# Two graph attention layers over 212,500 edges with normalised node updates

A Trainium2 kernel in raw Bass, and a series of changes to it. Each change is traced through the code, then its result is given.

The kernel runs two attention layers over 416 chunks of 512 edges, each followed by a phase over the nodes. In each edge phase the gpsimd queue gathers source rows, the sync queue loads a 64-node window at each chunk's base, and the tensor, scalar and vector queues form weights and add a per-window sum into `acc`. The second edge phase, `edges1`, keeps a running maximum per destination in `third` and rescales `acc` when that maximum rises. Each queue runs a Fori loop of unrolled chunks followed by a peeled last turn. Buffers rotate over 2, 4, 8 or 16 slots, and counting semaphores order the engines, with thresholds computed from the chunk number.

## The inputs

The reference program's inputs, by name, type and shape:

~~~text
x: float32 [12500, 128]
src: int32 [212500]
dst: int32 [212500]
edge_attr_128: float32 [212500, 128]
L0_gnn_WQ: float32 [128, 128]
L0_gnn_WK: float32 [128, 128]
L0_gnn_WV: float32 [128, 128]
L0_gnn_WE: float32 [128, 128]
L0_gnn_bn_gamma: float32 [128]
L0_gnn_bn_beta: float32 [128]
L1_gnn_W: float32 [128, 128]
L1_gnn_att_src: float32 [128]
L1_gnn_att_dst: float32 [128]
L1_gnn_bias_gat: float32 [128]
L1_gnn_W1: float32 [128, 128]
L1_gnn_b1: float32 [128]
L1_gnn_g1: float32 [128]
L1_gnn_be1: float32 [128]
L1_gnn_W2: float32 [128, 128]
L1_gnn_b2: float32 [128]
L1_gnn_g2: float32 [128]
L1_gnn_be2: float32 [128]
~~~

## The kernel

This version passes the check below. Parts that the changes do not touch are left out, as marked.

~~~python
from contextlib import ExitStack
import concourse.bass as bass
from concourse import mybir
F32 = mybir.dt.float32
I32 = mybir.dt.int32
ALU = mybir.AluOpType
ACT = mybir.ActivationFunctionType
AX = mybir.AxisListType.X
P = 128
D = 128
H = 8
DH = D // H
N = 12500
E = 212500
G = 512
NG = -(-N // G)
NP = NG * G
T = G // P
CE = 512
K = CE // P
U, V = 8, 16
B = 8
STAGES = 3
NC = -(-(-(-E // CE)) // V) * V
CR = 104
CJ = NC // CR
W = 64
SG = N // NG
ROW1 = 132
LAST = E - (NC - 1) * CE
FAR_ROW = 32
SHIFTS = N // W + 1
FAR = 1.0e6
MASKED = -1.0e30
NORM_EPS = 1e-5
PIECES = ((0, 3), (3, 12), (12, NG))
XK_PIECES = ((0, 2), (2, 6), (6, 11), (11, 18), (18, NG))
LEAD = 2
DMA_LEAD = 16
ATTN_EPS = 1e-6
SM_EPS = 1e-16
SLOPE = 0.2
CLIP = 5.0
# ... lines 44 to 53 left out
def alone(eng, passed):
    eng.sem_inc(passed, 1)
def lead(eng, sems, by):
    for sem in sems:
        eng.sem_inc(sem, by)
def counted(nc, ctx, m, name):
    m["used"].append(ctx.enter_context(nc.semaphore(name)))
    return m["used"][-1]
# ... lines 62 to 74 left out
def over_chunks(eng, body, last, slots):
    turns = last // slots - 1
    with eng.Fori(0, turns) as turn:
        for u in range(slots):
            body(turn * slots + u, u, False)
    for c in range(turns * slots, last):
        body(c, c % slots, True)
# ... lines 82 to 93 left out
                windows(c)
            windows(NC - 1)
def window_base(nc, eng, m, c, j):
    base = eng.value_load(m["base_row"][0:1, bass.ds(c, 1)], min_val=0, max_val=N - 1)
    return nc.s_assert_within(base + j * W, 0, N - 1, skip_runtime_bounds_check_because="j*64 is at most the chunk's "
                              "largest destination less base[c]")
def base_registers(eng, ctx, n, name):
    return [ctx.enter_context(eng.register(name=f"{name}{i}")) for i in range(n)]
def load_bases(eng, m, regs, c):
    eng.load(regs, m["base_row"][0:1, bass.ds(c, len(regs))])
def known_base(nc, eng, reg):
    return nc.s_assert_within(eng.snap(reg), 0, N - 1, skip_runtime_bounds_check_because="a chunk's base is one of its destinations")
def at(i, n):
    return bass.ds(i * n, n)
def row(ap, i):
    entry = ap[bass.ds(i, 1)]
    return entry.rearrange("a p k d -> p (a k) d") if len(ap.shape) == 4 else entry.rearrange("a p k -> p (a k)")
def before(i, slot, each, slots):
    return (i - slot) * (each // slots)
def landed(i, slot, each, slots):
    return before(i, slot, each, slots) + each
def build(nc, xt, xk, src_cols, dst_rows, dst_cols, edges, weights, vectors, out):
    with ExitStack() as ctx:
        def sb(name, shape, dt=F32):
            return ctx.enter_context(nc.sbuf_tensor(name, shape, dt))
        def dram(name, shape, dt=F32):
            return nc.dram_tensor(name, shape, dt, kind="Internal").ap()
# ... lines 121 to 141 left out
        m["passed"] = ctx.enter_context(nc.semaphore("passed"))
        m["rows_in"] = [ctx.enter_context(nc.semaphore(f"rows_in{i}")) for i in range(V)]
# ... lines 144 to 151 left out
def edges0(nc, m, xk, src_cols, dst_rows, dst_cols, edges, weights, vectors):
    with ExitStack() as ctx:
        sem = lambda name: counted(nc, ctx, m, name)
        sb = lambda name, shape, dt=F32: ctx.enter_context(nc.sbuf_tensor(name, shape, dt))
        ps = lambda name, shape: ctx.enter_context(nc.psum_tensor(name, shape, F32))
# ... lines 157 to 197 left out
        ps_hott = ps("ps_hott", [P, 2, CE])
        ps_pair = ps("ps_pair", [P, 2, 2, CE])
        ps_eh = ps_pair[:, 0].rearrange("p b (k d) -> p b k d", d=D)
        ps_q = ps_pair[:, 1].rearrange("p b (k d) -> p b k d", d=D)
        ps_sum = ps("ps_sum", [P, 2, CE // 2])
        ps_iota = ps("ps_iota", [P, CE])[:, 0:W]
        regs = ctx.enter_context(ExitStack())
        block = ctx.enter_context(nc.Block())
        @block.sync
        def _(sp):
            sp.dma_start(rows_i, dst_rows.rearrange("(p j) e -> p j e", j=CJ)).then_inc(rows_in, 16)
            sp.dma_start(cols_i, dst_cols).then_inc(cols_in, 16)
            def load_src(first, i):
                sp.dma_start(idx[:, i], src_cols[:, bass.ds(first, B * K)]).then_inc(src_in[i], 16)
            def load_edges(c, u):
                sp.dma_start(eat[:, u % 4], edges[bass.ds(c, 1)].rearrange("a d e -> d (a e)")).then_inc(edge_in[u % 4], 16)
            bases = base_registers(sp, regs, V, "sp0_base")
            def load_window(u, j):
                base = known_base(nc, sp, bases[j])
                sp.dma_start(qw[:, u % 4], m["q_table"][bass.ds(base, W), :]).then_inc(window_in[u % 4], 16)
            load_src(0, 0)
            load_src(B * K, 1)
            sp.wait_ge(base_ready, 1)
            sp.dma_start(m["base_table"].rearrange("(p j) -> p j", j=CJ), base_i[0:CR, :]).then_inc(base_stored, 16)
            sp.dma_start(m["far_table"].rearrange("(p j) -> p j", j=CJ), far_i[0:CR, :]).then_inc(base_stored, 16)
# ... lines 223 to 227 left out
            sp.wait_ge(base_stored, 32)
            sp.dma_start(m["base_row"][0:1, 0:NC], m["base_table"].unsqueeze(0)).then_inc(base_back, 16)
            sp.dma_start(m["base_row"][FAR_ROW:FAR_ROW + 1, 0:NC], m["far_table"].unsqueeze(0)).then_inc(base_back, 16)
            sp.dma_start(base_all_i[:], m["base_table"].partition_broadcast(P)).then_inc(base_back, 16)
            for g in range(6, NG):
                store_kv(g)
            for u in range(4):
                load_edges(u, u)
            for g in range(NG):
                sp.wait_ge(taken, 2 * NG + g + 1)
                sp.dma_start(q_rows[g], q_out[:, g % 2].rearrange("p k d -> p (k d)")).then_inc(q_stored[g % 2], 16)
            sp.wait_ge(base_back, 48)
            for s in range(2):
                sp.wait_ge(q_stored[s], 16 * ((NG + 1 - s) // 2))
            load_bases(sp, m, bases[0:4], 0)
            for u in range(4):
                load_window(u, u)
            def body(c, v, peeled):
                if v == 0:
                    load_bases(sp, m, bases[0:V - 4] if peeled else bases, c + 4)
                sp.wait_ge(spread, c + 1 + LEAD)
                if not (peeled and c + 4 >= NC):
                    load_edges(c + 4, v)
                    load_window(v, v)
                if v % B == 5 and not (peeled and c + 11 >= NC):
                    sp.wait_ge(kv_in[7], landed(c, v % U, 16 * K, U))
                    load_src((c - v) * K + (v // B + 2) * (B * K), v // B)
            over_chunks(sp, body, NC, V)
        @block.gpsimd
        def _(pool):
            nc.gpsimd.memset(m["ident"][:], 0.0).then_inc(ident_zero, 1)
            pool.wait_ge(ident_zero, 1)
            nc.gpsimd.affine_select(out=m["ident"][:], in_=m["ident"][:], compare_op=ALU.not_equal, fill=1.0,
                                    base=0, pattern=[[-1, P]], channel_multiplier=1).then_inc(made, 1)
            nc.gpsimd.iota(m["iota"][:], pattern=[[1, W]], base=0, channel_multiplier=0,
                           allow_small_or_imprecise_dtypes=True).then_inc(made, 1)
            nc.gpsimd.iota(m["shifts"][:], pattern=[[W, SHIFTS]], base=0, channel_multiplier=0,
                           allow_small_or_imprecise_dtypes=True).then_inc(made, 1)
            nc.gpsimd.memset(m["power"][:], -0.5).then_inc(made, 1)
            pool.wait_ge(scratch_free, 1)
            nc.gpsimd.memset(acc[:, 0], 0.0).then_inc(clear, 1)
            def gather(c, v, last=False):
                u, i = v % U, v // B
                if u == 0:
                    pool.wait_ge(src_in[i], landed(c, v, 16, V))
                alone(pool, m["passed"])
                for k in range(-(-LAST // P) if last else K):
# ... lines 275 to 282 left out
            def body(c, v, peeled):
                pool.wait_ge(summed, c + 1 + LEAD)
                gather(c + U, (v + U) % V, peeled and c + U == NC - 1)
# ... lines 286 to 289 left out
        def _(pe):
# ... lines 291 to 303 left out
            for g in range(NG):
                pe.wait_ge(taken, 2 * NG - 2 + g // 2 * 2 if g < 4 else 2 * NG + g - 3)
                for k in range(T):
                    mm = nc.tensor.matmul(ps_pair[:, 1 - g % 4 // 2, g % 2, at(k, D)], nodes_x[:, g, k], m["w"][:, WQ], start=True, stop=True)
# ... lines 308 to 310 left out
            def turn(c, u):
# ... lines 312 to 316 left out
                mm.then_inc(turned, 1)
            def spread_out(c, u, first=False):
                b = u % 2
                pe.wait_ge(edge_in[u % 4], landed(c, u % 4, 16, 4))
                if not first:
                    pe.wait_ge(gated, c - 1 + LEAD)
                for k in range(K):
                    nc.tensor.matmul(ps_eh[:, b, k], eat[:, u % 4, at(k, P)], m["w"][:, WE], start=True, stop=True)
                pe.wait_ge(window_in[u % 4], landed(c, u % 4, 16, 4))
                pe.wait_ge(copied, c + 1 + LEAD)
                for k in range(K):
# ... lines 328 to 341 left out
            def body(c, u, peeled):
                if not (peeled and c + 2 >= NC):
                    turn(c + 2, (u + 2) % U)
                if not (peeled and c + 1 >= NC):
                    spread_out(c + 1, (u + 1) % U)
                sum_up(c, u)
            over_chunks(pe, body, NC, U)
        @block.scalar
        def _(act):
# ... lines 351 to 362 left out
            for g in range(NG):
# ... lines 364 to 366 left out
                nc.scalar.activation(q_out[:, g % 2].rearrange("p k d -> p (k d)"), ps_pair[:, 1 - g % 4 // 2, g % 2],
                                     ACT.Identity, scale=DH ** -0.5).then_inc(taken, 1)
            def copy_out(c, u, first=False):
                b = u % 2
                act.wait_ge(turned, c + 1)
                if not first:
                    act.wait_ge(spread, c - 1 + LEAD)
                nc.scalar.copy(hott[:, b], ps_hott[0:W, b]).then_inc(copied, 1)
            def weigh(c, u, first=False):
                b = u % 2
                act.wait_ge(scored, c + 1)
                if not first:
                    act.wait_ge(summed, c - 1 + LEAD)
                nc.scalar.activation(pex[:, b].rearrange("p k (h d) -> p (k h) d", d=DH),
                                     score[:, b].unsqueeze(2).to_broadcast([P, K * H, DH]), ACT.Exp).then_inc(weighed, 1)
            copy_out(0, 0, True)
            copy_out(1, 1, True)
            weigh(0, 0, True)
            def body(c, u, peeled):
                if not (peeled and c + 2 >= NC):
                    copy_out(c + 2, (u + 2) % U)
                if not (peeled and c + 1 >= NC):
                    weigh(c + 1, (u + 1) % U)
            over_chunks(act, body, NC, U)
        @block.vector
        def _(dve):
# ... lines 393 to 422 left out
            def attend(c, u):
# ... lines 424 to 426 left out
                dve.wait_ge(spread, c + 1 + LEAD)
                dve.wait_ge(kv_in[u], landed(c, u, 16 * K, U) - short)
                nc.vector.tensor_tensor(prod[:].rearrange("p (k d) -> p k d", d=D), ps_q[:, b],
                                        kv[:, u, :, 0:D], ALU.mult).then_inc(mult, 1)
                dve.wait_ge(mult, c * 2 + 1)
                nc.vector.tensor_tensor(prod[:], prod[:], flat(ps_eh[:, b]), ALU.mult).then_inc(gated, 1)
                dve.wait_ge(gated, c + 1 + LEAD)
                nc.vector.tensor_reduce(score[:, b], prod[:].rearrange("p (h d) -> p h d", d=DH), AX,
                                        ALU.add).then_inc(mult, 1)
                dve.wait_ge(mult, c * 2 + 2)
                nc.vector.tensor_scalar(score[:, b], score[:, b], CLIP, -CLIP, ALU.min, ALU.max).then_inc(scored, 1)
            def value(c, u):
                b = u % 2
                dve.wait_ge(weighed, c + 1)
                values = kv[:, u, :, D:2 * D]
                nc.vector.tensor_tensor(values, values, pex[:, b], ALU.mult).then_inc(valued, 1)
            bases = base_registers(dve, regs, U, "dve0_base")
            def add_up(c, u):
                b = u % 2
                window = acc[:, 0:2, bass.ds(known_base(nc, dve, bases[u]), W)]
                dve.wait_ge(summed, c + 1 + LEAD)
                dve.wait_ge(added, c + LEAD)
                nc.vector.tensor_tensor(window, window, ps_sum[:, b, 0:2 * W].rearrange("p (a w) -> p a w", w=W),
                                        ALU.add).then_inc(added, 1)
            one_hot(0, 0)
            one_hot(1, 1)
            one_hot(2, 2)
            dve.wait_ge(projected, 3 * NG)
            nc.vector.memset(acc[:, 1], ATTN_EPS).then_inc(clear, 1)
            attend(0, 0)
            value(0, 0)
            dve.wait_ge(clear, 2)
            def body(c, u, peeled):
                if u == 0:
                    load_bases(dve, m, bases, c)
                if not (peeled and c + 3 >= NC):
                    one_hot(c + 3, (u + 3) % U)
                if not (peeled and c + 1 >= NC):
                    attend(c + 1, (u + 1) % U)
                add_up(c, u)
                if not (peeled and c + 1 >= NC):
                    value(c + 1, (u + 1) % U)
            over_chunks(dve, body, NC, U)
def far_windows0(nc, m, src_cols, edges):
    with ExitStack() as ctx:
        sem = lambda name: counted(nc, ctx, m, name)
        sb = lambda name, shape, dt=F32: ctx.enter_context(nc.sbuf_tensor(name, shape, dt))
        ps = lambda name, shape: ctx.enter_context(nc.psum_tensor(name, shape, F32))
# ... lines 475 to 490 left out
        def _(sp):
            def body(c, j, visit):
                sp.dma_start(idx[:], src_cols[:, at(c, K)]).then_inc(src_in, 16)
                base = window_base(nc, sp, m, c, j)
                sp.dma_start(qw[:], m["q_table"][bass.ds(base, W), :]).then_inc(edge_in, 16)
                sp.dma_start(eat[:], edges[bass.ds(c, 1)].rearrange("a d e -> d (a e)")).then_inc(edge_in, 16)
                sp.wait_ge(added, visit)
            over_far_windows(sp, m, body)
        @block.gpsimd
        def _(pool):
            def body(c, j, visit):
                pool.wait_ge(src_in, visit * 16)
                alone(pool, m["passed"])
                for k in range(K):
                    nc.gpsimd.indirect_dma_start(
                        out=kv[:, k], out_offset=None, in_=m["kv_table"],
                        in_offset=bass.IndirectOffsetOnAxis(ap=idx[:, k:k + 1], axis=0)).then_inc(kv_in, 16)
            over_far_windows(pool, m, body)
# ... lines 509 to 533 left out
        def _(act):
            def body(c, j, visit):
                act.wait_ge(turned, visit)
                nc.scalar.copy(hott[:], ps_hott[0:W, :]).then_inc(copied, 1)
                act.wait_ge(scored, visit)
                nc.scalar.activation(pex[:].rearrange("p k (h d) -> p (k h) d", d=DH),
                                     score[:].unsqueeze(2).to_broadcast([P, K * H, DH]), ACT.Exp).then_inc(weighed, 1)
            over_far_windows(act, m, body)
        @block.vector
# ... lines 543 to 583 left out
def nodes0(nc, m, xt):
    with ExitStack() as ctx:
        sem = lambda name: counted(nc, ctx, m, name)
        sb = lambda name, shape, dt=F32: ctx.enter_context(nc.sbuf_tensor(name, shape, dt))
        ps = lambda name, shape: ctx.enter_context(nc.psum_tensor(name, shape, F32))
# ... lines 589 to 635 left out
        def _(sp):
            sp.dma_start(m["den_rows"], acc[0:P:DH, 1, :]).then_inc(den_out, 16)
            for piece, (first, end) in enumerate(PIECES):
                sp.dma_start(third[:, first * G:end * G], xt[:, first * G:end * G]).then_inc(xt_in[piece], 16)
            sp.wait_ge(den_out, 16)
            sp.dma_start(den[:], m["den_rows"].rearrange("h (a n) -> (h a) n", a=P // H)).then_inc(den_in, 16)
            sp.wait_ge(inverted, 1)
            sp.dma_start(m["inv_rows"].rearrange("h (a n) -> (h a) n", a=P // H), den[:]).then_inc(inv_out, 16)
            sp.wait_ge(inv_out, 16)
            inverse_back(sp, range(0, H, 2))
            lead(sp, [*x1t_out, *row_out], DMA_LEAD)
            def body(g, s):
                sp.wait_ge(x1t_ready, g + 1)
                sp.dma_start(m["x1t_table"][:, at(g, G)], x1t[:, s]).then_inc(x1t_out[s], 16)
                sp.wait_ge(row_ready, g + 1 + LEAD)
                sp.dma_start(row(table, g), xl[:, s]).then_inc(row_out[s], 16)
                sp.dma_start(m["ad_row"][at(g, G)].unsqueeze(0), ad[:, s]).then_inc(row_out[s], 16)
            over_groups(sp, body)
            for s in range(2):
                sp.wait_ge(x1t_out[s], 16 * ((NG + 1 - s) // 2) + DMA_LEAD)
                sp.wait_ge(row_out[s], 32 * ((NG + 1 - s) // 2) + DMA_LEAD)
        @block.gpsimd
        def _(pool):
            for piece, (first, end) in enumerate(PIECES):
                pool.wait_ge(xt_in[piece], 16)
                with pool.Fori(first, end) as g:
                    pool.wait_ge(divided, g + 1)
                    nc.gpsimd.tensor_tensor(acc[:, 0, at(g, G)], acc[:, 0, at(g, G)], third[:, at(g, G)],
                                            ALU.add).then_inc(h_ready, 1)
            pool.wait_ge(bn_var, 1)
            one_over_deviation(nc, dev[:], mv[:, 1:2], m["power"][:, 0:1]).then_inc(bn_dev, 1)
            pool.wait_ge(scale_ready, 1)
            nc.gpsimd.memset(acc[:, 1], 1.0).then_inc(ones_set, 1)
            with pool.Fori(0, NG) as g:
                pool.wait_ge(ln_var, g + 1)
                one_over_deviation(nc, lrs[:], lmv[:, :, 1], m["power"][:]).then_inc(ln_dev, 1)
            pool.wait_ge(ones_set, 1)
# ... lines 673 to 703 left out
            def body(g, s):
                multiply(g, s)
                if exists(g + 3):
                    turn_y(g + 3, 1 - s)
                if exists(g + 1):
                    turn_x1(g + 1)
# ... lines 710 to 741 left out
            def body(g, s):
                keep_x1t(g, s)
                if exists(g + 1):
                    layer_norm(g + 1, 1 - s)
                if exists(g + 4):
                    batch_norm(g + 4, s)
                rows_out(g, s)
            over_groups_ahead(act, body)
        @block.vector
        def _(dve):
# ... lines 752 to 754 left out
            def divide(g):
                part = acc[:, 0, at(g, G)]
                nc.vector.tensor_tensor(part, part, acc[:, 1, at(g, G)], ALU.mult).then_inc(divided, 1)
            def slice_stats(g):
                dve.wait_ge(h_ready, g + 1)
# ... lines 760 to 783 left out
            def add_x(g, s):
                dve.wait_ge(hn_ready, g + 1)
                nc.vector.tensor_tensor(y[:, s], hn[:, s], third[:, at(g, G)], ALU.add).then_inc(y_ready, 1)
            def node_moments(g, s):
                dve.wait_ge(y_turned, g + 1)
                moments(nc, Steps(dve, ln_step, g * 2).ordered, lambda: alone(dve, m["passed"]), ps_y[:, s], lst, lmv).then_inc(ln_var, 1)
            def statistics(g, s):
                dve.wait_ge(ln_dev, g + 1)
                nc.vector.tensor_copy(lsc[:, s], lrs[:])
                nc.vector.scalar_tensor_tensor(lsh[:, s], lmv[:, :, 0], -1.0, lrs[:], ALU.mult,
                                               ALU.mult).then_inc(ln_ready, 1)
            def take(g):
                dve.wait_ge(logit_made, g + 1)
# ... lines 797 to 800 left out
                dve.wait_ge(taken, 2 * g + 2 + LEAD)
                nc.vector.scalar_tensor_tensor(third[:, at(g, G)], logit[:], SLOPE, logit[:], ALU.mult, ALU.max).then_inc(kept, 1)
            add_x(0, 0)
            add_x(1, 1)
# ... lines 805 to 808 left out
            def body(g, s):
                if exists(g + 1):
                    statistics(g + 1, 1 - s)
                if exists(g + 3):
                    add_x(g + 3, 1 - s)
                if exists(g + 2):
                    node_moments(g + 2, s)
                take(g)
            over_groups_ahead(dve, body)
            dve.wait_ge(kept, NG + LEAD)
def edges1(nc, m, src_cols):
    with ExitStack() as ctx:
        sem = lambda name: ctx.enter_context(nc.semaphore(name))
        sb = lambda name, shape, dt=F32: ctx.enter_context(nc.sbuf_tensor(name, shape, dt))
        ps = lambda name, shape: ctx.enter_context(nc.psum_tensor(name, shape, F32))
        src_in = [sem(f"src1_in{i}") for i in range(2)]
        ad_in = [sem(f"ad_in{u}") for u in range(U)]
        xl_in = m["rows_in"]
        past = [16 * K * (NC // U) - (16 * (K - 1) if u == U - 1 else 0) if u < U else 0 for u in range(V)]
        summed_logit, leaky, off_ready, masked = sem("summed_logit"), sem("leaky"), sem("off_ready"), sem("masked")
        largest, turned, column = sem("largest"), sem("max_turned"), sem("max_column")
        spread, max_step, shifted = sem("max_spread"), sem("max_step"), sem("shifted")
        weighed, summed, rescaled, added, set_up = sem("weighed1"), sem("summed1"), sem("rescaled"), sem("added1"), sem("set_up")
        max_written, slots_summed = sem("max_written"), sem("slots_summed")
        idx = sb("idx1", [P, 2, B * K], I32)
        adw = sb("adw", [P, U, W])
        xg = sb("xg", [P, V, K, ROW1])
        ones = m["w"][:, WQ]
        raw = sb("raw", [P, 4, K, W])
        off = sb("off", [P, K, W])
        top = sb("top", [P, 2, W])
        col = sb("col", [W, 2])
        newm = sb("newm", [P, 2, W])
        drop = sb("drop", [P, 2, W])
        pw = sb("pw", [P, 2, K, W])
        pws = sb("pws", [P, 2, W])
        ps_lg = ps("ps_lg", [P, 4, G])
        lg, fade = ps_lg[:, :, 0:K * W].rearrange("p b (k w) -> p b k w", w=W), ps_lg[:, :, K * W:(K + 1) * W]
        ps_tops = ps("ps_tops", [P, 2, G])
        ps_top, ps_max = ps_tops[:, :, 0:P], ps_tops[:, :, P:P + W]
        ps_sum = ps("ps_sum1", [P, 2, CE // 2])
        ps_iota = ps("ps_iota1", [P, G])[:, 0:W]
        regs = ctx.enter_context(ExitStack())
        block = ctx.enter_context(nc.Block())
        acc, third = m["acc"], m["third"]
        @block.sync
        def _(sp):
            def load_src(first, i):
                sp.dma_start(idx[:, i], src_cols[:, bass.ds(first, B * K)]).then_inc(src_in[i], 16)
            bases = base_registers(sp, regs, U, "sp1_base")
            def load_window(u):
                base = known_base(nc, sp, bases[u])
                sp.dma_start(adw[:, u], m["ad_row"][bass.ds(base, W)].partition_broadcast(P)).then_inc(ad_in[u], 16)
            load_src(0, 0)
            load_src(B * K, 1)
            load_bases(sp, m, bases, 0)
            for u in range(U):
                load_window(u)
            def body(c, u, peeled):
                if u % U == 0 and not (peeled and c + U >= NC):
                    load_bases(sp, m, bases, c + U)
                sp.wait_ge(largest, c + 1)
                if not (peeled and c + U >= NC):
                    load_window(u % U)
                if u % B == 0 and not (peeled and c + 2 * B >= NC):
                    sp.wait_ge(xl_in[u + B - 1], landed(c, u, 16 * K, V) + past[u + B - 1])
                    load_src((c - u) * K + (u // B + 2) * (B * K), u // B)
            over_chunks(sp, body, NC, V)
            for finished in m["used"]:
                sp.sem_clear(finished)
        @block.gpsimd
        def _(pool):
            def gather(c, u, last=False):
                if u % B == 0:
                    pool.wait_ge(src_in[u // B], landed(c, u, 16, V))
                alone(pool, m["passed"])
                for k in range(-(-LAST // P) if last else K):
                    nc.gpsimd.indirect_dma_start(
                        out=xg[:, u, k], out_offset=None, in_=m["xl_table"],
                        in_offset=bass.IndirectOffsetOnAxis(ap=idx[:, u // B, u % B * K + k:u % B * K + k + 1],
                                                            axis=0)).then_inc(xl_in[u], 16)
            for u in range(V):
                gather(u, u)
            def body(c, u, peeled):
                pool.wait_ge(summed, c + 1 + LEAD)
                gather(c + V, u, peeled and c + V == NC - 1)
            over_chunks(pool, body, NC - V, V)
        @block.tensor
        def _(pe):
# ... lines 898 to 902 left out
            def spread_max(c, u):
                pe.wait_ge(column, c + 1)
                nc.tensor.matmul(ps_max[:, u % 2, 0:W], col[:, u % 2:u % 2 + 1].to_broadcast([W, P]),
                                 m["ident"][0:W, 0:W], start=True, stop=True).then_inc(spread, 1)
            def sum_up(c, u):
                b = u % 2
                pe.wait_ge(slots_summed, c + 1)
                for k in range(K):
                    nc.tensor.matmul(ps_sum[:, b, 0:W], xg[:, u, k, 0:D], pw[:, b, k], start=(k == 0), stop=(k == K - 1))
                nc.tensor.matmul(ps_sum[:, b, W:2 * W], ones, pws[:, b], start=True, stop=True).then_inc(summed, 1)
            for c in range(3):
                turn_top(c, c)
# ... lines 915 to 917 left out
            def body(c, u, peeled):
                if not (peeled and c + 3 >= NC):
                    spread_max(c + 3, (u + 3) % V)
                if not (peeled and c + 4 >= NC):
                    turn_top(c + 4, (u + 4) % V)
                if not (peeled and c + 1 >= NC):
                    sum_up(c + 1, (u + 1) % V)
            over_chunks(pe, body, NC, V)
        @block.scalar
        def _(act):
            lead(act, [weighed], LEAD)
            bases = base_registers(act, regs, V + 2, "act1_base")
            def weigh(c, u, j, first=False):
                b = u % 2
                base = known_base(nc, act, bases[j])
                act.wait_ge(shifted, c + 1)
                if not first:
                    act.wait_ge(summed, c - 1 + LEAD)
                nc.scalar.copy(third[:, bass.ds(base, W)], newm[:, b]).then_inc(max_written, 1)
                nc.scalar.activation(fade[:, u % 4], drop[:, b], ACT.Exp)
                nc.scalar.activation(pw[:, b], lg[:, u % 4], ACT.Exp).then_inc(weighed, 1)
            def logits(c, u, first=False):
                if not first:
                    act.wait_ge(weighed, c - 3 + LEAD)
                act.wait_ge(ad_in[u % U], landed(c, u % U, 16, U))
                short = 16 * (K - -(-LAST // P)) if isinstance(c, int) and c == NC - 1 else 0
                act.wait_ge(xl_in[u], landed(c, u, 16 * K, V) + past[u] - short)
                for k in range(K):
                    last = nc.scalar.activation(raw[:, u % 4, k], adw[:, u % U], ACT.Identity, bias=xg[:, u, k, D:D + 1])
                last.then_inc(summed_logit, 1)
            for c in range(4):
                logits(c, c, True)
            load_bases(act, m, bases[0:2], 0)
            weigh(0, 0, 0, True)
            weigh(1, 1, 1, True)
            logits(4, 4)
            def body(c, u, peeled):
                if u == 0:
                    load_bases(act, m, bases[0:V] if peeled else bases, c)
                if not (peeled and c + 2 >= NC):
                    weigh(c + 2, (u + 2) % V, u + 2)
                if not (peeled and c + 5 >= NC):
                    logits(c + 5, (u + 5) % V)
            over_chunks(act, body, NC, V)
        @block.vector
        def _(dve):
            nc.vector.memset(ones, 1.0).then_inc(set_up, 1)
            nc.vector.tensor_copy(ps_iota, m["iota"][:]).then_inc(set_up, 1)
            dve.wait_ge(set_up, 2)
            def find_off(c, u):
                t = raw[:, u % 4]
                dve.wait_ge(summed_logit, c + 1)
                nc.vector.scalar_tensor_tensor(lg[:, u % 4], t, SLOPE, t, ALU.mult, ALU.max).then_inc(leaky, 1)
                nc.vector.tensor_tensor(off[:], m["dst_local"][:, bass.ds(c, 1), :].rearrange("p a k -> p (a k)")
                                        .unsqueeze(2).to_broadcast([P, K, W]),
                                        ps_iota.unsqueeze(1).to_broadcast([P, K, W]),
                                        ALU.not_equal).then_inc(off_ready, 1)
            def mask(c, u):
                t = lg[:, u % 4]
                dve.wait_ge(off_ready, c + 1)
                dve.wait_ge(leaky, c + 1)
                nc.vector.scalar_tensor_tensor(t, off[:], MASKED, t, ALU.mult, ALU.add).then_inc(masked, 1)
            def find_top(c, u):
                dve.wait_ge(masked, c + 1)
                nc.vector.tensor_reduce(top[:, u % 2], lg[:, u % 4].rearrange("p k w -> p w k"), AX,
                                        ALU.max).then_inc(largest, 1)
            def max_column(c, u):
                b = u % 2
                dve.wait_ge(turned, c + 1)
                nc.vector.tensor_reduce(col[:, b:b + 1], ps_top[0:W, b, 0:P], AX, ALU.max).then_inc(column, 1)
            bases = base_registers(dve, regs, U + 2, "dve1_base")
            def new_max(c, u, j, first=False):
                b = u % 2
                running = third[:, bass.ds(known_base(nc, dve, bases[j]), W)]
                if not first:
                    dve.wait_ge(max_written, c)
                dve.wait_ge(spread, c + 1)
                nc.vector.tensor_tensor(newm[:, b], running, ps_max[:, b, 0:W], ALU.max).then_inc(max_step, 1)
                return running
            def shift(c, u, running):
                b = u % 2
                dve.wait_ge(max_step, c + 1)
                nc.vector.tensor_tensor(drop[:, b], running, newm[:, b], ALU.subtract)
                nc.vector.tensor_tensor(lg[:, u % 4], lg[:, u % 4], newm[:, b].unsqueeze(1).to_broadcast([P, K, W]),
                                        ALU.subtract).then_inc(shifted, 1)
            def sum_slots(c, u):
                dve.wait_ge(weighed, c + 1 + LEAD)
                nc.vector.tensor_reduce(pws[:, u % 2], pw[:, u % 2].rearrange("p k w -> p w k"), AX,
                                        ALU.add).then_inc(slots_summed, 1)
            def rescale(c, u, j):
                window = acc[:, 0:2, bass.ds(known_base(nc, dve, bases[j]), W)]
                dve.wait_ge(weighed, c + 1 + LEAD)
                nc.vector.tensor_tensor(window, window, fade[:, u % 4].unsqueeze(1).to_broadcast([P, 2, W]),
                                        ALU.mult).then_inc(rescaled, 1)
                return window
            def add_up(c, u, window):
                dve.wait_ge(rescaled, c + 1)
                dve.wait_ge(summed, c + 1 + LEAD)
                nc.vector.tensor_tensor(window, window, ps_sum[:, u % 2, 0:2 * W].rearrange("p (a w) -> p a w", w=W),
                                        ALU.add).then_inc(added, 1)
            load_bases(dve, m, bases[0:2], 0)
            for c in range(2):
                find_off(c, c)
                mask(c, c)
                find_top(c, c)
                max_column(c, c)
                shift(c, c, new_max(c, c, c, c == 0))
            for c in range(2, 4):
                find_off(c, c)
                mask(c, c)
                find_top(c, c)
                if c == 2:
                    max_column(c, c)
            sum_slots(0, 0)
            def body(c, u, peeled):
                done = lambda ahead: peeled and c + ahead >= NC
                if u == 0:
                    load_bases(dve, m, bases[0:U] if peeled else bases, c)
                if not done(3):
                    max_column(c + 3, (u + 3) % U)
                if not done(4):
                    find_off(c + 4, (u + 4) % U)
                if not done(2):
                    running = new_max(c + 2, (u + 2) % U, u + 2)
                if not done(4):
                    mask(c + 4, (u + 4) % U)
                if not done(2):
                    shift(c + 2, (u + 2) % U, running)
                window = rescale(c, u, u)
                if not done(4):
                    find_top(c + 4, (u + 4) % U)
                add_up(c, u, window)
                if not done(1):
                    sum_slots(c + 1, (u + 1) % U)
                dve.wait_ge(added, c + 1)
            over_chunks(dve, body, NC, U)
def far_windows1(nc, m, src_cols):
    with ExitStack() as ctx:
        sem = lambda name: ctx.enter_context(nc.semaphore(name))
        sb = lambda name, shape, dt=F32: ctx.enter_context(nc.sbuf_tensor(name, shape, dt))
        ps = lambda name, shape: ctx.enter_context(nc.psum_tensor(name, shape, F32))
# ... lines 1059 to 1075 left out
        def _(sp):
            def body(c, j, visit):
                sp.dma_start(idx[:], src_cols[:, at(c, K)]).then_inc(src_in, 16)
                base = window_base(nc, sp, m, c, j)
                sp.dma_start(adw[:], m["ad_row"][bass.ds(base, W)].partition_broadcast(P)).then_inc(ad_in, 16)
                sp.wait_ge(added, visit)
            over_far_windows(sp, m, body)
        @block.gpsimd
        def _(pool):
            def body(c, j, visit):
                pool.wait_ge(src_in, visit * 16)
                alone(pool, m["passed"])
                for k in range(K):
                    nc.gpsimd.indirect_dma_start(
                        out=xg[:, k], out_offset=None, in_=m["xl_table"],
                        in_offset=bass.IndirectOffsetOnAxis(ap=idx[:, k:k + 1], axis=0)).then_inc(xl_in, 16)
            over_far_windows(pool, m, body)
        @block.tensor
        def _(pe):
            pe.wait_ge(ones_set, 1)
            def body(c, j, visit):
                pe.wait_ge(largest, visit)
                alone(pe, m["passed"])
                nc.tensor.transpose(ps_top[0:W, 0:P], top[:], m["ident"][:]).then_inc(turned, 1)
                pe.wait_ge(column, visit)
                nc.tensor.matmul(ps_max[:, 0:W], col[:].to_broadcast([W, P]), m["ident"][0:W, 0:W],
                                 start=True, stop=True).then_inc(spread, 1)
                pe.wait_ge(weighed, visit)
                for k in range(K):
                    nc.tensor.matmul(ps_sum[:, 0:W], xg[:, k, 0:D], pw[:, k], start=(k == 0), stop=(k == K - 1))
                for k in range(K):
                    mm = nc.tensor.matmul(ps_sum[:, W:2 * W], ones[:], pw[:, k], start=(k == 0), stop=(k == K - 1))
                mm.then_inc(summed, 1)
            over_far_windows(pe, m, body)
        @block.scalar
        def _(act):
            def body(c, j, visit):
                act.wait_ge(ad_in, visit * 16)
                act.wait_ge(xl_in, visit * (16 * K))
                for k in range(K):
                    last = nc.scalar.activation(lg[:, k], adw[:], ACT.Identity, bias=xg[:, k, D:D + 1])
                last.then_inc(summed_logit, 1)
                base = window_base(nc, act, m, c, j)
                act.wait_ge(shifted, visit)
                nc.scalar.activation(fade[:], drop[:], ACT.Exp)
                nc.scalar.copy(third[:, bass.ds(base, W)], newm[:])
                nc.scalar.activation(pw[:], lg[:], ACT.Exp).then_inc(weighed, 1)
            over_far_windows(act, m, body)
        @block.vector
        def _(dve):
            nc.vector.memset(ones[:], 1.0).then_inc(ones_set, 1)
            dve.sem_inc(step, 6)
            def body(c, j, visit):
# ... lines 1129 to 1136 left out
                do(nc.vector.scalar_tensor_tensor(lg[:], off[:], MASKED, lg[:], ALU.mult, ALU.add))
                nc.vector.tensor_reduce(top[:], lg[:].rearrange("p k w -> p w k"), AX, ALU.max).then_inc(largest, 1)
                dve.wait_ge(turned, visit)
                nc.vector.tensor_reduce(col[:], ps_top[0:W, 0:P], AX, ALU.max).then_inc(column, 1)
# ... lines 1141 to 1155 left out
def nodes1(nc, m, out):
    with ExitStack() as ctx:
        sem = lambda name: ctx.enter_context(nc.semaphore(name))
        sb = lambda name, shape, dt=F32: ctx.enter_context(nc.sbuf_tensor(name, shape, dt))
        ps = lambda name, shape: ctx.enter_context(nc.psum_tensor(name, shape, F32))
# ... lines 1161 to 1204 left out
            def load(g, s):
                sp.dma_start(x1t[:, s], m["x1t_table"][:, at(g, G)]).then_inc(x1_in[s], 16)
            load(0, 0)
            load(1, 1)
            def body(g, s, ahead=True):
                if ahead:
                    sp.wait_ge(y_ready, g + 1 + LEAD)
                    load(g + 2, s)
                sp.wait_ge(normed, g + 1 + LEAD)
                sp.dma_start(row(out_g, g), xo[:, s]).then_inc(out_stored[s], 16)
# ... lines 1215 to 1222 left out
        def _(pool):
            for layer in range(2):
                pool.wait_ge(bn_var, layer + 1)
                one_over_deviation(nc, dev[:, layer:layer + 1], mv[:, layer, 1:2], m["power"][:, 0:1]).then_inc(bn_dev, 1)
            with pool.Fori(0, NG) as g:
                pool.wait_ge(ln_var, g + 1)
                one_over_deviation(nc, lrs[:], lmv[:, :, 1], m["power"][:]).then_inc(ln_dev, 1)
        @block.tensor
        def _(pe):
            lead(pe, [*lin, y_turned], LEAD)
            nc.tensor.matmul(ps_y[:, 0, 0, 0:1], w[:, WM1], vec[:, BGAT:BGAT + 1], start=True, stop=True).then_inc(bias_made, 1)
            def linear(layer, source, ready, slots):
                def body(g, s):
                    pe.wait_ge(ready, g + 1)
                    if not (isinstance(g, int) and g < 2):
                        pe.wait_ge(lin_out[layer], g - 1 + LEAD)
                    nc.tensor.matmul(ps_lin[:, s % 2, 0:SG], w[:, WM1 + layer], source[:, s, 0:SG],
                                     start=True, stop=True).then_inc(lin[layer], 1)
                over_groups_ahead(pe, body, slots)
            linear(0, quot, divided, 4)
            linear(1, r, relu_ready, 2)
            def turn_y(g, s):
                pe.wait_ge(y_ready, g + 1 + LEAD)
                if not (isinstance(g, int) and g < 2):
                    pe.wait_ge(normed, g - 1 + LEAD)
                for k in range(T):
                    mm = nc.tensor.transpose(ps_y[:, s, k], y[:, s, at(k, P)], m["ident"][:])
                mm.then_inc(y_turned, 1)
            over_groups_ahead(pe, turn_y)
# ... lines 1252 to 1282 left out
            def body(g, s):
                normalise(g, s)
                if exists(g + 3):
                    last_relu(g + 3, 1 - s)
# ... lines 1287 to 1353 left out
            def body(g, s):
                statistics(g, s)
                if exists(g + 2):
                    add_x1(g + 2, s)
                if exists(g + 1):
                    node_moments(g + 1, 1 - s)
            over_groups_ahead(dve, body)
_WEIGHTS = ["L0_gnn_WQ", "L0_gnn_WK", "L0_gnn_WV", "L0_gnn_WE", "L1_gnn_W", "L1_gnn_W1", "L1_gnn_W2"]
_VECTORS = ["L0_gnn_bn_gamma", "L0_gnn_bn_beta", "L1_gnn_att_src", "L1_gnn_att_dst", "L1_gnn_bias_gat", "L1_gnn_b1",
            "L1_gnn_g1", "L1_gnn_be1", "L1_gnn_b2", "L1_gnn_g2", "L1_gnn_be2"]
def kernel(**inputs):
# ... lines 1365 to 1382 left out
    args = [nc.dram_tensor(f"in_{n}", a.shape, mybir.dt.from_np(a.dtype), kind="ExternalInput").ap()
            for n, a in arrays.items()]
    out = nc.dram_tensor("out", (NP, D), F32, kind="ExternalOutput").ap()
# ... lines 1386 to 1389 left out
~~~

## The check

Each version is built for the chip and then run in the instruction-level simulator with its race detector on. The run must end, and the outputs must be finite and agree with the reference within bounds. A version can fail by a data race (a PSUM bank conflict among them), a semaphore race, a deadlock, NaN or inf, wrong values, a read of memory that it has not written, or a refusal by the build. The simulator fills memory that was never written with NaN and refuses most reads of bytes that still belong to an earlier tile.

## Change 1, to the kernel above

~~~diff
--- before.py
+++ after.py
@@ -201,7 +201,6 @@
         ps_q = ps_pair[:, 1].rearrange("p b (k d) -> p b k d", d=D)
         ps_sum = ps("ps_sum", [P, 2, CE // 2])
         ps_iota = ps("ps_iota", [P, CE])[:, 0:W]
-        regs = ctx.enter_context(ExitStack())
         block = ctx.enter_context(nc.Block())
         @block.sync
         def _(sp):
@@ -211,9 +210,8 @@
                 sp.dma_start(idx[:, i], src_cols[:, bass.ds(first, B * K)]).then_inc(src_in[i], 16)
             def load_edges(c, u):
                 sp.dma_start(eat[:, u % 4], edges[bass.ds(c, 1)].rearrange("a d e -> d (a e)")).then_inc(edge_in[u % 4], 16)
-            bases = base_registers(sp, regs, V, "sp0_base")
-            def load_window(u, j):
-                base = known_base(nc, sp, bases[j])
+            def load_window(c, u):
+                base = sp.value_load(m["base_row"][0:1, bass.ds(c, 1)], min_val=0, max_val=N - 1)
                 sp.dma_start(qw[:, u % 4], m["q_table"][bass.ds(base, W), :]).then_inc(window_in[u % 4], 16)
             load_src(0, 0)
             load_src(B * K, 1)
@@ -239,16 +237,13 @@
             sp.wait_ge(base_back, 48)
             for s in range(2):
                 sp.wait_ge(q_stored[s], 16 * ((NG + 1 - s) // 2))
-            load_bases(sp, m, bases[0:4], 0)
             for u in range(4):
                 load_window(u, u)
             def body(c, v, peeled):
-                if v == 0:
-                    load_bases(sp, m, bases[0:V - 4] if peeled else bases, c + 4)
                 sp.wait_ge(spread, c + 1 + LEAD)
                 if not (peeled and c + 4 >= NC):
                     load_edges(c + 4, v)
-                    load_window(v, v)
+                    load_window(c + 4, v)
                 if v % B == 5 and not (peeled and c + 11 >= NC):
                     sp.wait_ge(kv_in[7], landed(c, v % U, 16 * K, U))
                     load_src((c - v) * K + (v // B + 2) * (B * K), v // B)
@@ -440,10 +435,10 @@
                 dve.wait_ge(weighed, c + 1)
                 values = kv[:, u, :, D:2 * D]
                 nc.vector.tensor_tensor(values, values, pex[:, b], ALU.mult).then_inc(valued, 1)
-            bases = base_registers(dve, regs, U, "dve0_base")
             def add_up(c, u):
                 b = u % 2
-                window = acc[:, 0:2, bass.ds(known_base(nc, dve, bases[u]), W)]
+                base = dve.value_load(m["base_row"][0:1, bass.ds(c, 1)], min_val=0, max_val=N - 1)
+                window = acc[:, 0:2, bass.ds(base, W)]
                 dve.wait_ge(summed, c + 1 + LEAD)
                 dve.wait_ge(added, c + LEAD)
                 nc.vector.tensor_tensor(window, window, ps_sum[:, b, 0:2 * W].rearrange("p (a w) -> p a w", w=W),
@@ -457,8 +452,6 @@
             value(0, 0)
             dve.wait_ge(clear, 2)
             def body(c, u, peeled):
-                if u == 0:
-                    load_bases(dve, m, bases, c)
                 if not (peeled and c + 3 >= NC):
                     one_hot(c + 3, (u + 3) % U)
                 if not (peeled and c + 1 >= NC):
@@ -855,7 +848,7 @@
         def _(sp):
             def load_src(first, i):
                 sp.dma_start(idx[:, i], src_cols[:, bass.ds(first, B * K)]).then_inc(src_in[i], 16)
-            bases = base_registers(sp, regs, U, "sp1_base")
+            bases = base_registers(sp, regs, U, "sp_base")
             def load_window(u):
                 base = known_base(nc, sp, bases[u])
                 sp.dma_start(adw[:, u], m["ad_row"][bass.ds(base, W)].partition_broadcast(P)).then_inc(ad_in[u], 16)
@@ -926,7 +919,7 @@
         @block.scalar
         def _(act):
             lead(act, [weighed], LEAD)
-            bases = base_registers(act, regs, V + 2, "act1_base")
+            bases = base_registers(act, regs, V + 2, "act_base")
             def weigh(c, u, j, first=False):
                 b = u % 2
                 base = known_base(nc, act, bases[j])
@@ -985,7 +978,7 @@
                 b = u % 2
                 dve.wait_ge(turned, c + 1)
                 nc.vector.tensor_reduce(col[:, b:b + 1], ps_top[0:W, b, 0:P], AX, ALU.max).then_inc(column, 1)
-            bases = base_registers(dve, regs, U + 2, "dve1_base")
+            bases = base_registers(dve, regs, U + 2, "dve_base")
             def new_max(c, u, j, first=False):
                 b = u % 2
                 running = third[:, bass.ds(known_base(nc, dve, bases[j]), W)]
~~~

In `edges0`, the sync and vector queues now read each chunk's window base with their own `value_load` instead of from registers filled a turn at a time, and registers in `edges1` are renamed. Two things are to be checked: whether every `value_load` of `base_row` in `add_up` follows the DMAs counted by `base_back`, and whether `load_window(c + 4, v)` pairs chunk `c + 4`'s base with the right `qw` slot.

The old `load_bases(dve, m, bases, c)` stood at the top of `body` for `u == 0` and read eight entries, chunks `c` to `c + 7`. Each new `value_load` reads one entry inside `add_up`, further down the same queue. Ahead of every one stands `attend(0, 0)` with `dve.wait_ge(spread, c + 1 + LEAD)`, the count on which the sync queue reuses a chunk's `qw` slot. `spread_out` for chunk 0 waits on `window_in[0]`, and that DMA is issued after `sp.wait_ge(base_back, 48)`, three DMAs of 16. The row is complete when `add_up` reads it.

In the sync `body`, `v` is `c % 16`, so `qw[:, u % 4]` is slot `c % 4`, equal to `(c + 4) % 4`, and the index is `c + 4`. The reader's `landed(c, u % 4, 16, 4)` gives 32 for chunk 6: slot 2's second DMA, after chunk 2's. `sp.wait_ge(spread, c + 1 + LEAD)` precedes the overwrite of chunk `c`'s window, and the peeled guard stops at index 415. Base and slot belong to the same chunk.

Verdict: it passes the check.

Result: the version passed the check.

## Change 2, to the kernel above

~~~diff
--- before.py
+++ after.py
@@ -926,10 +926,9 @@
         @block.scalar
         def _(act):
             lead(act, [weighed], LEAD)
-            bases = base_registers(act, regs, V + 2, "act1_base")
-            def weigh(c, u, j, first=False):
+            def weigh(c, u, first=False):
                 b = u % 2
-                base = known_base(nc, act, bases[j])
+                base = act.value_load(m["base_row"][0:1, bass.ds(c, 1)], min_val=0, max_val=N - 1)
                 act.wait_ge(shifted, c + 1)
                 if not first:
                     act.wait_ge(summed, c - 1 + LEAD)
@@ -947,15 +946,12 @@
                 last.then_inc(summed_logit, 1)
             for c in range(4):
                 logits(c, c, True)
-            load_bases(act, m, bases[0:2], 0)
-            weigh(0, 0, 0, True)
-            weigh(1, 1, 1, True)
+            weigh(0, 0, True)
+            weigh(1, 1, True)
             logits(4, 4)
             def body(c, u, peeled):
-                if u == 0:
-                    load_bases(act, m, bases[0:V] if peeled else bases, c)
                 if not (peeled and c + 2 >= NC):
-                    weigh(c + 2, (u + 2) % V, u + 2)
+                    weigh(c + 2, (u + 2) % V)
                 if not (peeled and c + 5 >= NC):
                     logits(c + 5, (u + 5) % V)
             over_chunks(act, body, NC, V)
~~~

In `edges1`, the scalar queue's `weigh` now reads its chunk's base from `base_row` with a `value_load`, replacing the `act1_base` registers loaded once per turn. Two things are to be checked: whether the scalar engine's registers suffice for the `value_load` calls in the unrolled `body` and the peeled chunks, and whether each `weigh` copies `newm` into `third` at the base of the chunk it handles.

The replaced code held `V + 2` = 18 named registers on the scalar queue throughout the block. The new `base` has one use, `third[:, bass.ds(base, W)]` in the `copy`; the two `Exp` activations after it index by `u` alone. The prologue makes 2 loads, the unrolled `body` 16, and the peeled turn 14, for chunks 402 to 415. None of these values is carried into the next `weigh`, so the demand falls from 18 held registers to one base at a time.

For the address, `weigh(c + 2, (u + 2) % V)` reads `base_row` at `c + 2`. The register it replaces, `bases[u + 2]`, was loaded from the turn's first chunk and held the same element. On the vector queue `new_max(c + 2, (u + 2) % U, u + 2)` reads `third` through that entry too, and writes `newm` at the parity of `c + 2`, which is also `b` here. `act.wait_ge(shifted, c + 1)` still precedes the `copy`, and `max_written` still follows it. Each maximum returns to the window it was read from.

Verdict: it passes the check.

Result: the version passed the check.

## Change 3, on top of change 1

~~~diff
--- before.py
+++ after.py
@@ -822,7 +822,7 @@
         largest, turned, column = sem("largest"), sem("max_turned"), sem("max_column")
         spread, max_step, shifted = sem("max_spread"), sem("max_step"), sem("shifted")
         weighed, summed, rescaled, added, set_up = sem("weighed1"), sem("summed1"), sem("rescaled"), sem("added1"), sem("set_up")
-        max_written, slots_summed = sem("max_written"), sem("slots_summed")
+        slots_summed = sem("slots_summed")
         idx = sb("idx1", [P, 2, B * K], I32)
         adw = sb("adw", [P, U, W])
         xg = sb("xg", [P, V, K, ROW1])
@@ -831,8 +831,7 @@
         off = sb("off", [P, K, W])
         top = sb("top", [P, 2, W])
         col = sb("col", [W, 2])
-        newm = sb("newm", [P, 2, W])
-        drop = sb("drop", [P, 2, W])
+        drop = sb("drop", [P, 4, W])
         pw = sb("pw", [P, 2, K, W])
         pws = sb("pws", [P, 2, W])
         ps_lg = ps("ps_lg", [P, 4, G])
@@ -919,15 +918,12 @@
         @block.scalar
         def _(act):
             lead(act, [weighed], LEAD)
-            bases = base_registers(act, regs, V + 2, "act_base")
-            def weigh(c, u, j, first=False):
+            def weigh(c, u, first=False):
                 b = u % 2
-                base = known_base(nc, act, bases[j])
                 act.wait_ge(shifted, c + 1)
                 if not first:
                     act.wait_ge(summed, c - 1 + LEAD)
-                nc.scalar.copy(third[:, bass.ds(base, W)], newm[:, b]).then_inc(max_written, 1)
-                nc.scalar.activation(fade[:, u % 4], drop[:, b], ACT.Exp)
+                nc.scalar.activation(fade[:, u % 4], drop[:, u % 4], ACT.Exp)
                 nc.scalar.activation(pw[:, b], lg[:, u % 4], ACT.Exp).then_inc(weighed, 1)
             def logits(c, u, first=False):
                 if not first:
@@ -940,15 +936,12 @@
                 last.then_inc(summed_logit, 1)
             for c in range(4):
                 logits(c, c, True)
-            load_bases(act, m, bases[0:2], 0)
-            weigh(0, 0, 0, True)
-            weigh(1, 1, 1, True)
+            weigh(0, 0, True)
+            weigh(1, 1, True)
             logits(4, 4)
             def body(c, u, peeled):
-                if u == 0:
-                    load_bases(act, m, bases[0:V] if peeled else bases, c)
                 if not (peeled and c + 2 >= NC):
-                    weigh(c + 2, (u + 2) % V, u + 2)
+                    weigh(c + 2, (u + 2) % V)
                 if not (peeled and c + 5 >= NC):
                     logits(c + 5, (u + 5) % V)
             over_chunks(act, body, NC, V)
@@ -979,19 +972,15 @@
                 dve.wait_ge(turned, c + 1)
                 nc.vector.tensor_reduce(col[:, b:b + 1], ps_top[0:W, b, 0:P], AX, ALU.max).then_inc(column, 1)
             bases = base_registers(dve, regs, U + 2, "dve_base")
-            def new_max(c, u, j, first=False):
-                b = u % 2
+            def new_max(c, u, j):
                 running = third[:, bass.ds(known_base(nc, dve, bases[j]), W)]
-                if not first:
-                    dve.wait_ge(max_written, c)
                 dve.wait_ge(spread, c + 1)
-                nc.vector.tensor_tensor(newm[:, b], running, ps_max[:, b, 0:W], ALU.max).then_inc(max_step, 1)
+                nc.vector.tensor_tensor(drop[:, u % 4], running, ps_max[:, u % 2, 0:W], ALU.subtract)
+                nc.vector.tensor_tensor(running, running, ps_max[:, u % 2, 0:W], ALU.max).then_inc(max_step, 1)
                 return running
             def shift(c, u, running):
-                b = u % 2
                 dve.wait_ge(max_step, c + 1)
-                nc.vector.tensor_tensor(drop[:, b], running, newm[:, b], ALU.subtract)
-                nc.vector.tensor_tensor(lg[:, u % 4], lg[:, u % 4], newm[:, b].unsqueeze(1).to_broadcast([P, K, W]),
+                nc.vector.tensor_tensor(lg[:, u % 4], lg[:, u % 4], running.unsqueeze(1).to_broadcast([P, K, W]),
                                         ALU.subtract).then_inc(shifted, 1)
             def sum_slots(c, u):
                 dve.wait_ge(weighed, c + 1 + LEAD)
@@ -1000,8 +989,8 @@
             def rescale(c, u, j):
                 window = acc[:, 0:2, bass.ds(known_base(nc, dve, bases[j]), W)]
                 dve.wait_ge(weighed, c + 1 + LEAD)
-                nc.vector.tensor_tensor(window, window, fade[:, u % 4].unsqueeze(1).to_broadcast([P, 2, W]),
-                                        ALU.mult).then_inc(rescaled, 1)
+                nc.vector.scalar_tensor_tensor(window, fade[:, u % 4].unsqueeze(1).to_broadcast([P, 2, W]), 1.0, window,
+                                               ALU.min, ALU.mult).then_inc(rescaled, 1)
                 return window
             def add_up(c, u, window):
                 dve.wait_ge(rescaled, c + 1)
@@ -1014,7 +1003,7 @@
                 mask(c, c)
                 find_top(c, c)
                 max_column(c, c)
-                shift(c, c, new_max(c, c, c, c == 0))
+                shift(c, c, new_max(c, c, c))
             for c in range(2, 4):
                 find_off(c, c)
                 mask(c, c)
~~~

In `edges1`, the vector queue updates the running maximum in `third` in place, `newm` and `max_written` go, and `rescale` caps `fade` at 1. Two things are to be checked: whether each `new_max` reads `third` only after earlier chunks' writes to overlapping windows are complete, and whether `exp` of the uncapped `drop`, limited to 1, gives the right factor for every column.

`new_max` now writes `running` in `third` and raises `max_step`. `shift` for the same chunk waits `dve.wait_ge(max_step, c + 1)`, and the next chunk's `new_max` follows that wait on the vector queue. The scalar queue no longer writes `third`, so overlapping windows are read after the earlier write is complete.

`drop` is now `running` minus `ps_max`, taken before any maximum. `mask` adds `MASKED` = -1.0e30 wherever an edge's destination is another column, so a column with no edge in the chunk has `ps_max` = -1.0e30. With 212500 / 12500 = 17 edges per node, 512 edges average 30 destinations, fewer than the 64 columns. `running` starts as the finite value `take` stored, so already in chunk 0 such columns hold `drop` of about 1.0e30.

`weigh(0)` applies `ACT.Exp` to it, and the exponential exceeds the fp32 range: `fade` receives inf. The `ALU.min` with 1.0 in `rescale` runs later and would turn that factor into the right 1. The check still counts the inf the activation makes.

Verdict: it produces NaN or inf.

Result: the version produced NaN or inf.

~~~text
NonfiniteError: dt.float32@drop_set:[[256, 128], [1, 64]]_acted has 3968 nonfinite elements, 48.4375%
~~~
